# A change to a kernel

A Trainium2 kernel in raw Bass. Each change is traced through the code before it is run; then its result is given, and at the end why.

## The inputs

From the reference program:

~~~python
kernel_name = 'mk_prb_d1_jaxref_r8_b80a78'
~~~

The reference program's inputs, by name, type and shape:

~~~text
L0_attn_x: float32 [2, 2048, 128]
L0_attn_W_spin: float32 [128, 128]
L0_attn_b_spin: float32 [128]
L0_attn_W_global: float32 [128, 128]
L0_attn_W_J: float32 [128, 128]
L0_attn_beta: float32 [1]
L0_ffn_Wg: float32 [16, 128]
L0_ffn_bg: float32 [16]
L0_ffn_Wgu: float32 [16, 128, 256]
L0_ffn_bgu: float32 [16, 256]
L0_ffn_Wd: float32 [16, 128, 128]
L0_ffn_bd: float32 [16, 128]
~~~

## The kernel

This version passes the check below. Parts that the changes do not touch are left out, as marked.

~~~python
from contextlib import ExitStack
import concourse.bass as bass
from concourse import mybir
F32 = mybir.dt.float32
F32R = mybir.dt.float32r
BF16 = mybir.dt.bfloat16
U32 = mybir.dt.uint32
I32 = mybir.dt.int32
ALU = mybir.AluOpType
ACT = mybir.ActivationFunctionType
AX = mybir.AxisListType
P = 128
# ... lines 13 to 15 left out
def build(nc, x, W_spin, b_spin, W_global, W_J, beta, Wg, bg, Wgu, bgu, Wd, bd, out):
    NB, N, D = x.shape
    NE, _, F2 = Wgu.shape
    F = F2 // 2
    assert D == P and F == P and N == 2048 and NB == 2 and NE == 16
    TB = N // P
    NT = NB * TB
    CB = TB // 4
    NCH = NT // 4
    NSB = NCH
    STEPS = NSB * TB
    NSLOT_TILES = 2 * NT + NE
    NG = NSLOT_TILES // 4
    WC = F2 + D
    AC = D + NE
    SCALE = 1.0 / float(D) ** 0.5
# ... lines 32 to 34 left out
    MOE_AT = 5 * TB
    x_v = x.rearrange("b (p t) d -> b p t d", p=P)
    out_v = out.rearrange("b (p t) d -> b p t d", p=P)
    slots_x = nc.dram_tensor("slots_x", [NSLOT_TILES * P, D], F32, kind="Internal").ap()
    slots_y = nc.dram_tensor("slots_y", [NSLOT_TILES * P, D], F32, kind="Internal").ap()
    slots_x_v = slots_x.rearrange("(s p) d -> p s d", p=P)
    slots_y_v = slots_y.rearrange("(s p) d -> p s d", p=P)
    with ExitStack() as ctx:
        def sb(name, shape, dt=F32):
            return ctx.enter_context(nc.sbuf_tensor(name, shape, dt))
        def over(*groups):
            for group in groups[:-1]:
                with ExitStack() as turn:
                    yield [turn.enter_context(nc.sbuf_tensor(*t)) for t in group]
            yield [sb(*t) for t in groups[-1]]
# ... lines 50 to 56 stand in the diff
        (late,), (rows1,) = over((("late", [P, 2 * TB * D], F32),), (("rows1", [P, 2, TB, D], F32R),))
        rows = [sb("rows0", [P, 2, TB, D], F32R), rows1]
        gq = sb("gq", [P, 3, 2, 512], F32R)
        sl = sb("sl", [P, NT, AC])
        field, logit = sl[:, :, 0:D], sl[:, :, D:AC]
        (w3_st,), (ph,) = over((("w3_st", [P, 4, P], F32),), (("ph", [P, RING, 512], F32R),))
        (wg_f,), (pl,) = over((("wg_f", [NE, P], F32),), (("pl", [P, RING, 512], F32R),))
# ... lines 64 to 70 stand in the diff
        ident = sb("ident", [P, P])
        onesr = sb("onesr", [P, P], F32R)
        tri = sb("tri", [P, P], BF16)
        onesb = sb("onesb", [P, P], BF16)
# ... lines 75 to 78 left out
        AEh, AEl = sb("AEh", [P, NB, D + 2], F32R), sb("AEl", [P, NB, D], F32R)
# ... lines 80 to 83 left out
        stats = sb("stats", [P, NT, 6])
        mv = sb("mv", [P, NT, 2])
        rstd = sb("rstd", [P, NT])
        shift = sb("shift", [P, NT])
        epsc = sb("epsc", [P, 1])
        xsum = sb("xsum", [P, NB, CB + 1])
        mx4 = sb("mx4", [P, 4, 4])
        rden = sb("rden", [P, 4])
        w_slot = sb("w_slot", [P, NG, 4])
        warm = sb("warm", [P, 1])
        iot = sb("iot", [P, NSLOT_TILES], I32)
        mk = sb("mk", [P, 8, NT])
        w12 = sb("w12", [P, 2, NT])
        posu = sb("posu", [P, 2, NT], U32)
# ... lines 98 to 104 stand in the diff
        bufs = [late[:, 512 * k:512 * k + 512] for k in range(8)]
        KEY, OH1, OH2, TOT, INC, RANK = (w.rearrange("p (t e) -> p t e", t=NT) for w in bufs[0:6])
        MASK = bufs[6].rearrange("p (e t) -> p e t", e=NE)
        count_of = bufs[5][0:1, 0:NSLOT_TILES]
        small = bufs[7][:, 0:5 * NE].rearrange("p (k e) -> p k e", e=NE)
        rev, j128 = bufs[7][:, 5 * NE:6 * NE], bufs[7][:, 6 * NE:6 * NE + NT]
        def slot_hl(k):
            return tuple(w[:, k].rearrange("p (a b) -> p a b", a=4) for w in (ph, pl))
        slotT = [slot_hl(0), slot_hl(1)]
# ... lines 114 to 117 left out
        MX = PS[:, 4:6]
        O = PS[:, 6:8]
        T = MX
        ld_x = [sem(f"ld_x{c}") for c in range(NCH)]
        ld_w, ld_g, ld_o = sem("ld_w"), sem("ld_g"), sem("ld_o")
        ld_b, ld_e, ld_e0 = sem("ld_b"), sem("ld_e"), sem("ld_e0")
        consts, route_consts, zeroed = sem("consts"), sem("route_consts"), sem("zeroed")
        dchain = sem("dchain")
        dev_in, dev_out, rstd_ready = sem("dev_in"), sem("dev_out"), sem("rstd_ready")
        xn_ready = [sem(f"xn_ready{c}") for c in range(NCH)]
        folded, turned_w, w_out = sem("folded"), sem("turned_w"), sem("w_out")
        w_cut, bend_fill, bend_out = sem("w_cut"), sem("bend_fill"), sem("bend_out")
        h_fill, h_out, h_cut = sem("h_fill"), sem("h_out"), sem("h_cut")
        row_h, row_l = [sem("row_h0"), sem("row_h1")], [sem("row_l0"), sem("row_l1")]
        s_fill, s_hi, s_lo = sem("s_fill"), sem("s_hi"), sem("s_lo")
        exp_done, pv_done = sem("exp_done"), sem("pv_done")
        mx_fill, mx_free = sem("mx_fill"), sem("mx_free")
        nmz_ready, cr_done = sem("nmz_ready"), sem("cr_done")
        e_fill, e_free = sem("e_fill"), sem("e_free")
        mean_ready, grow_ready = sem("mean_ready"), sem("grow_ready")
        o_hi, o_lo = sem("o_hi"), sem("o_lo")
        tanh_ready = sem("tanh_ready")
        wfold, w_row, w_hi, w_lo = sem("wfold"), sem("w_row"), sem("w_hi"), sem("w_lo")
        b_one, bd_hi, bd_lo, wbd_clear, wbd_in = sem("b_one"), sem("bd_hi"), sem("bd_lo"), sem("wbd_clear"), sem("wbd_in")
        dlt, exp_dlt = sem("dlt"), sem("exp_dlt")
        oh_ready, routed, eid_ready, route_done = sem("oh_ready"), sem("routed"), sem("eid_ready"), sem("route_done")
        scat = [sem("scat0"), sem("scat1")]
        weights_in, w_kept, ones_in = sem("weights_in"), sem("w_kept"), sem("ones_in")
        route_dve, route_pool = sem("route_dve"), sem("route_pool")
        xg_in = [sem("xg_in0"), sem("xg_in1")]
        y_out = [sem("y_out0"), sem("y_out1")]
        t_fill, t_hi, t_lo = sem("t_fill"), sem("t_hi"), sem("t_lo")
# ... lines 150 to 157 stand in the diff
        GLOBAL_AT = {11: 0, 13: 1}
        COUNT_AT = {17: 0, 19: 1}
        def field_at(i):
            k, r = divmod(i - 24, TB)
            return (k, r // 2) if k >= 0 and r in (0, 2) and k not in (4, 7) else None
        def query_at(i):
            return i // TB + 2 if i % TB == 12 and i // TB + 2 < NSB else None
        s_order = [("T", 0), ("T", 1), ("T", 2), ("G", 0), ("T", 3), ("G", 1)]
        e_order = [("S", 0, h) for h in range(8)]
        for i in range(STEPS):
            if i == MOE_AT:
                e_order += [("F", 4, 0), ("F", 4, 1)]
            s_order.append(("X", i))
            if i in TURN_AT:
                s_order.append(("T", TURN_AT[i]))
# ... lines 173 to 178 left out
            if i in COUNT_AT:
                e_order.append(("R", COUNT_AT[i]))
            if field_at(i):
                e_order.append(("F", *field_at(i)))
# ... lines 183 to 190 stand in the diff
            return range(-(-4 * j // 3), -(-4 * (j + 1) // 3)) if j < 12 else ()
        def rows_fill(g):
            return g if isinstance(g, int) and g < 2 else 2 * g - 2
        def gated_fill(g):
            return g + NG if isinstance(g, int) and g >= NG - 2 else 2 * g + 3
        def bc(ap, shape, at):
            return ap.unsqueeze(at).broadcast_to(shape)
        def tiles4(ap):
            return ap.rearrange("p (a b) -> p a b", a=4)
        block = ctx.enter_context(nc.Block())
        @block.sync
        def _(sp):
            with nc.allow_non_contiguous_dma(reason="small vectors"):
                def load_x(c):
                    b, t = c // CB, 4 * (c % CB)
                    sp.dma_start(xn[:, 4 * c:4 * c + 4], x_v[b][:, t:t + 4]).then_inc(ld_x[c], 16)
                load_x(0)
                sp.dma_start(w3_st[:, 0], W_spin).then_inc(ld_w, 16)
                sp.dma_start(spinT[:, 0:1], b_spin.unsqueeze(1)).then_inc(ld_w, 16)
                sp.dma_start(w3_st[:, 1], W_J).then_inc(ld_w, 16)
                load_x(1)
                sp.dma_start(w3_st[0:NE, 3], Wg).then_inc(ld_g, 16)
                sp.dma_start(wg_f[:, 0:1], bg.unsqueeze(1)).then_inc(ld_g, 16)
                sp.dma_start(w3_st[:, 2], W_global).then_inc(ld_g, 16)
                load_x(2)
                load_x(3)
                sp.dma_start(betac[:], beta.partition_broadcast(P)).then_inc(ld_o, 16)
                for c in range(CB, NCH):
                    load_x(c)
                sp.dma_start(b_st[:, 0:F2], bgu).then_inc(ld_b, 16)
                sp.dma_start(b_st[:, F2:WC], bd).then_inc(ld_b, 16)
                sp.dma_start(w_f[:, :, 0:F2], Wgu.rearrange("e k n -> k e n")).then_inc(ld_e, 16)
                sp.dma_start(wgu0, Wgu[:, 0].partition_broadcast(P)).then_inc(ld_e0, 16)
                sp.dma_start(w_f[:, :, F2:WC], Wd.rearrange("e k n -> k e n")).then_inc(ld_e, 16)
# ... lines 225 to 231 stand in the diff
                sp.wait_ge(bd_hi, 1)
                sp.wait_ge(bd_lo, 1)
# ... lines 234 to 249 stand in the diff
                def results_out(g, u):
                    sp.wait_ge(y_ready, g - 1)
                    sp.dma_start(slots_y_v[:, bass.ds(4 * g - 8, 4)], xy[:, 2 + u]).then_inc(y_out[u], 16)
                rows_in(0, 0)
                rows_in(1, 1)
                with sp.Fori(1, NG // 2 - 1) as j:
                    for u in range(2):
                        rows_in(2 * j + u, u)
# ... lines 258 to 270 stand in the diff
        def _(pool):
            g = nc.gpsimd
            g.memset(ident[:], 0.0).then_inc(consts, 1)
            g.memset(epsc[:], EPS).then_inc(consts, 1)
            g.memset(bend[:, 0:1], 0.0).then_inc(consts, 1)
            pool.wait_ge(consts, 3)
            g.affine_select(out=ident[:], in_=ident[:], compare_op=ALU.not_equal, fill=1.0, base=0,
                            pattern=[[-1, P]], channel_multiplier=1).then_inc(consts, 1)
            g.memset(tri[:], 1.0).then_inc(consts, 1)
            pool.wait_ge(consts, 5)
            g.affine_select(out=tri[:], in_=tri[:], compare_op=ALU.is_gt, fill=0.0, base=0,
                            pattern=[[1, P]], channel_multiplier=-1).then_inc(consts, 1)
# ... lines 283 to 289 stand in the diff
            g.memset(AEh[0:1, :, D:D + 1].bitcast(F32), 1.0).then_inc(consts, 1)
            def rows_hi(c):
                g.tensor_copy(rows[c // CB][:, 0, 4 * (c % CB):4 * (c % CB) + 4], xn[:, 4 * c:4 * c + 4]).then_inc(row_h[c // CB], 1)
            def rows_lo(c):
                b, t = c // CB, 4 * (c % CB)
                g.tensor_tensor(rows[b][:, 1, t:t + 4], xn[:, 4 * c:4 * c + 4], rows[b][:, 0, t:t + 4].bitcast(F32),
                                ALU.subtract).then_inc(row_l[b], 1)
            def normalise(c):
                pool.wait_ge(rstd_ready, c + 1)
                for t in range(4 * c, 4 * c + 4):
                    ins = g.tensor_scalar(xn[:, t, 1:D], xn[:, t, 1:D], mv[:, t, 0:1], rstd[:, t:t + 1], ALU.subtract, ALU.mult)
                ins.then_inc(xn_ready[c], 1)
            def rows_in_two(c, n):
                pool.wait_ge(xn_ready[c], 1)
                rows_hi(c)
# ... lines 305 to 308 left out
            for c in range(CB):
# ... lines 310 to 313 left out
            for k in range(8):
                q = slice(k * NE // 8, (k + 1) * NE // 8)
                g.tensor_tensor(w_f[:, q, 0:F2], w_f[:, q, 0:F2], wgu0[:, q], ALU.subtract).then_inc(wfold, 1)
            pool.wait_ge(wfold, 8)
            g.memset(MASK, 1.0).then_inc(route_consts, 1)
            g.tensor_scalar(rev, iot[:, 0:NE], -1.0, float(NE), ALU.mult, ALU.add).then_inc(route_consts, 1)
            g.tensor_scalar(j128, iot[:, 0:NT], float(P), None, ALU.mult).then_inc(route_consts, 1)
# ... lines 321 to 323 left out
            for k in range(8):
# ... lines 325 to 327 left out
                g.tensor_tensor(wl[:, q], w_f[:, q], wh[:, q].bitcast(F32), ALU.subtract).then_inc(w_lo, 1)
            full, flat = [P, NT, NE], [P, NE, NT]
            for c in range(2):
                pool.wait_ge(route_dve, c + 1)
                g.tensor_tensor(KEY, KEY, bc(rev, full, 1), ALU.mult).then_inc(route_pool, 1)
            pool.wait_ge(route_dve, 3)
            g.tensor_tensor(ohb.rearrange("p (t e) -> p t e", t=NT), OH1, OH2, ALU.add).then_inc(oh_ready, 1)
            INC_E, TOT_E = (w.rearrange("p (e t) -> p e t", e=NE) for w in (bufs[4], bufs[3]))
            pool.wait_ge(route_dve, 4)
            g.tensor_tensor(INC_E, INC_E, TOT_E, ALU.subtract).then_inc(route_pool, 1)
            pool.wait_ge(route_dve, 5)
            pool.wait_ge(route_pool, 3)
            g.tensor_tensor(INC_E, INC_E, bc(small[:, 4], flat, 2), ALU.add).then_inc(route_pool, 1)
# ... lines 341 to 343 left out
            pool.wait_ge(zeroed, 16)
            pool.wait_ge(s_hi, s_no["T", NCH - 1] + 1)
            for c in range(2):
                if c:
                    pool.wait_ge(route_done, 1)
                    for k in range(CB, NCH):
                        t = 4 * (k - CB)
                        pool.wait_ge(row_h[1], k - CB + 1)
                        g.tensor_tensor(rows[1][:, 1, t:t + 4, 1:D], xn[:, TB + t:TB + t + 4, 1:D],
                                        rows[1][:, 0, t:t + 4, 1:D].bitcast(F32), ALU.subtract)
                    g.memset(rows[1][:, 0, :, 0:1].bitcast(F32), 1.0)
                    g.memset(rows[1][:, 1, :, 0:1].bitcast(F32), 0.0).then_inc(row_l[1], 1)
                    pool.wait_ge(scat[0], 16 * NT)
# ... lines 357 to 359 left out
                for t in range(NT):
                    pool.indirect_dma_start(slots_x, bass.IndirectOffsetOnAxis(ap=posu[:, c, t:t + 1], axis=0),
                                            xn[:, t], None).then_inc(scat[c], 16)
            def weights_out(n):
                u = n % 2
                pool.wait_ge(xg_in[u], 16 * (n // 2 + 1))
                g.tensor_copy(w_slot[:, n], xy[:, u, :, 0]).then_inc(w_kept, 1)
                pool.wait_ge(w_kept, n + 1)
                g.memset(xy[:, u, :, 0], 1.0).then_inc(ones_in, 1)
            weights_out(0)
# ... lines 370 to 396 stand in the diff
            def three(o, ah, al, bh, bl, start=True, stop=True):
                mm(o, ah, bh, start=start, stop=False)
                mm(o, ah, bl, start=False, stop=False)
# ... lines 400 to 405 left out
            def e_bank(*use):
                n = e_no[use]
# ... lines 408 to 410 left out
            def mx_bank(k, q):
                n = mx_no(k, q)
                if n >= 2:
                    before, use = divmod(n - 2, 17)
                    if use == 16:
                        pe.wait_ge(cr_done, before + 1)
# ... lines 417 to 419 left out
            pe.wait_ge(consts, 4)
# ... lines 421 to 425 left out
            turn(O[:, 0, 2 * P:3 * P], w3_st[:, 2], ident[:]).then_inc(turned_w, 1)
# ... lines 427 to 433 left out
            def queries(k):
                o = s_bank("G", k)
                b, c = k // CB, k % CB
                pe.wait_ge(s_lo, s_no["T", k] + 1)
# ... lines 438 to 461 left out
            def spins_and_logits(b, h):
                o = e_bank("S", b, h)
                pe.wait_ge(s_lo, s_no["T", CB * b + h // 2] + 1)
# ... lines 465 to 468 left out
                m.then_inc(e_fill, 1)
            for c in range(CB):
                pe.wait_ge(s_hi, s_no["T", c] + 1)
# ... lines 472 to 476 left out
                        spins_and_logits(0, 2 * c - 2 + a // 2)
            queries(1)
            pe.wait_ge(consts, 13)
# ... lines 480 to 485 stand in the diff
                o = s_bank("X", i)
                if j == 0:
                    pe.wait_ge(cr_done, k + 1)
                    if b and k == CB:
                        pe.wait_ge(s_lo, s_no["T", NCH - 1] + 1)
                three(o, xT[b][:, 0, j * P:(j + 1) * P], xT[b][:, 1, j * P:(j + 1) * P],
                      gq[:, k % 3, 0], gq[:, k % 3, 1]).then_inc(s_fill, 1)
            def values(i):
                k, j = divmod(i, TB)
                b = k // CB
                if j == 0 and k >= 2:
                    pe.wait_ge(o_lo, k - 1)
                if j == 0 and k in (5, 6):
                    pe.wait_ge(y_ready, NG)
                if k == 0 and j % 4 == 0:
                    pe.wait_ge(row_l[0], j // 4 + 1)
                if k == CB and j == 0:
                    pe.wait_ge(row_l[1], 1)
                pe.wait_ge(s_lo, s_no["X", i] + 1)
                m = three(O[:, k % 2], rows[b][:, 0, j], rows[b][:, 1, j], ph[:, i % RING], pl[:, i % RING],
                          start=j == 0, stop=j == TB - 1)
                m.then_inc(pv_done, 1)
            def global_row(b):
                o = e_bank("M", b)
                pe.wait_ge(mean_ready, b + 1)
                mm(o[:, 0:P], mean_bc[:], Cg[:], start=True, stop=True).then_inc(e_fill, 1)
            def count_pairs(k):
                o = e_bank("R", k)
                pe.wait_ge(oh_ready, 1)
                mm(o, (onesb, tri)[k][:], ohb, start=True, stop=True).then_inc(e_fill, 1)
            def fields(k, h):
                o = e_bank("F", k, h)
                b = k // CB
                pe.wait_ge(o_lo, k + 1)
                pe.wait_ge(grow_ready, b + 1)
                for a in range(2):
                    w, q = D + 2, slice((2 * h + a) * P, (2 * h + a + 1) * P)
                    mm(o[:, a * w:(a + 1) * w], oTh[:, q], AEh[:, b], start=True, stop=False)
                    mm(o[:, a * w:(a + 1) * w], oTl[:, q], AEh[:, b], start=False, stop=False)
                    m = mm(o[:, a * w:a * w + D], oTh[:, q], AEl[:, b], start=False, stop=True)
                m.then_inc(e_fill, 1)
            def step(i):
                k, j = divmod(i, TB)
# ... lines 529 to 533 left out
                if k + 1 < NSB:
                    for q in maxima_at(j):
                        maxima(k + 1, q, q // 4, q % 4)
                    if j == 13:
# ... lines 538 to 543 stand in the diff
                    global_row(GLOBAL_AT[i])
                if i in COUNT_AT:
                    count_pairs(COUNT_AT[i])
                if field_at(i):
                    fields(*field_at(i))
            for i in range(MOE_AT):
                step(i)
            wh2, wl2, wbd2 = (w[:].rearrange("p e n -> p (e n)") for w in (wh, wl, wbd))
            def experts_of(g, table, top):
                _, columns = nc.values_load_multi_w_load_instructions(
# ... lines 554 to 564 stand in the diff
                    cols = bass.ds(e, F2)
                    m = three(PS[:, 2 * u + a // 2, (a % 2) * F2:(a % 2 + 1) * F2], xh[:, a], xl[:, a], wh2[:, cols], wl2[:, cols])
                m.then_inc(gu_done, 1)
            def turn_gated(g, u, bank):
                pe.wait_ge(ga_ready, g + 1)
                for a in range(4):
                    m = turn(T[:, bank, a * P:(a + 1) * P], gu_sb[:, u, 1, a * P:(a + 1) * P], ident[:])
                m.then_inc(t_fill, 1)
            def down(u, at_w, at_b):
                gh, gl = gatedT[u]
                for a in range(4):
                    cols = bass.ds(at_w[a] + F2, D)
                    o = O[:, u, a * P:(a + 1) * P]
                    mm(o, onesr[:], wbd2[:, bass.ds(at_b[a], D)], start=True, stop=False)
                    m = three(o, gh[:, a], gl[:, a], wh2[:, cols], wl2[:, cols], start=False)
                m.then_inc(y_done, 1)
            TOP_W, TOP_B = (NE - 1) * WC, (NE - 1) * D
            def expert_step(g, u, rows=True, results=True):
                columns = experts_of(g, 0, TOP_W)
                if results:
                    down_w, down_b = experts_of(g - 2, 0, TOP_W), experts_of(g - 2, 1, TOP_B)
                pe.wait_ge(t_lo, rows_fill(g) + 1)
                if rows:
                    turn_slots(1 - u, 0, g + 2)
                gate_up(u, columns)
                turn_gated(g - 1, 1 - u, 1 if rows else 0)
# ... lines 591 to 607 stand in the diff
            expert_step(2, 0)
            expert_step(3, 1)
            with pe.Fori(2, NG // 2 - 1) as j:
                expert_step(2 * j, 0)
                expert_step(2 * j + 1, 1)
            expert_step(NG - 2, 0)
            expert_step(NG - 1, 1, rows=False)
            at_w, at_b = experts_of(NG - 2, 0, TOP_W), experts_of(NG - 2, 1, TOP_B)
            pe.wait_ge(t_lo, gated_fill(NG - 2) + 1)
            down(0, at_w, at_b)
            turn_gated(NG - 1, 1, 1)
            at_w, at_b = experts_of(NG - 1, 0, TOP_W), experts_of(NG - 1, 1, TOP_B)
            pe.wait_ge(t_lo, gated_fill(NG - 1) + 1)
            down(1, at_w, at_b)
            pe.wait_ge(up_ready, NG)
            for i in range(MOE_AT, STEPS):
# ... lines 624 to 626 left out
            fields(7, 0)
            fields(7, 1)
        @block.scalar
        def _(act):
            A = nc.scalar.activation
            def deviation(c):
                act.wait_ge(dev_in, c + 1)
                A(rstd[:, 4 * c:4 * c + 4], mv[:, 4 * c:4 * c + 4, 1], ACT.Sqrt, bias=epsc[:]).then_inc(dev_out, 1)
# ... lines 635 to 639 left out
            def tokens_hi(c):
                n, b = s_no["T", c], c // CB
                act.wait_ge(s_fill, n + 1)
                A(xT[b][:, 0, 512 * (c % CB):512 * (c % CB) + 512], S[:, n % 3], ACT.Identity,
                  accum_out=xsum[:, b, c % CB:c % CB + 1]).then_inc(s_hi, 1)
            def queries_hi(k):
                n = s_no["G", k]
                act.wait_ge(s_fill, n + 1)
                A(gq[:, k % 3, 0], S[:, n % 3], ACT.Copy).then_inc(s_hi, 1)
            def spins_out(b, h):
                act.wait_ge(e_fill, e_no["S", b, h] + 1)
                t = b * TB + 2 * h
                A(sl[:, t:t + 2], E[:, 0:2 * AC].rearrange("p (a n) -> p a n", a=2), ACT.Copy).then_inc(e_free, 1)
            act.wait_ge(consts, 3)
# ... lines 654 to 658 left out
            A(wglT[:], O[:, 0, 2 * P:3 * P], ACT.Copy).then_inc(w_out, 1)
            act.wait_ge(bend_fill, 1)
            A(bend[:, 1:P], O[:, 1, 1:P], ACT.Copy, scale=SCALE).then_inc(bend_out, 1)
# ... lines 662 to 667 left out
            A(Cg[:], O[:, 1, 2 * P:3 * P], ACT.Copy).then_inc(h_out, 1)
# ... lines 669 to 674 left out
            A(RGh[:], O[:, 0, 0:AC], ACT.Copy).then_inc(w_out, 1)
# ... lines 676 to 683 left out
            A(warm[:], epsc[:], ACT.Exp)
# ... lines 685 to 691 left out
            def exponent(i):
                n = s_no["X", i]
                act.wait_ge(s_fill, n + 1)
                A(S[:, n % 3], S[:, n % 3], ACT.Exp).then_inc(exp_done, 1)
            def prob_hi(i):
                n = s_no["X", i]
                if i >= RING:
                    act.wait_ge(pv_done, i - RING + 1)
                act.wait_ge(exp_done, i + 1)
                A(ph[:, i % RING], S[:, n % 3], ACT.Copy).then_inc(s_hi, 1)
            def shift_in(k):
                n = mx_no(k, 16)
                act.wait_ge(mx_fill, n + 1)
                A(gq[0:1, k % 3, 0], MX[0:1, n % 2], ACT.Copy).then_inc(cr_done, 1)
            def values_hi(k):
                if k == 0:
# ... lines 708 to 713 stand in the diff
                    act.wait_ge(ld_o, 16)
                A(field[:, 4 * k:4 * k + 4], field[:, 4 * k:4 * k + 4], ACT.Tanh, scale=betac[:]).then_inc(tanh_ready, 1)
            def step(i):
                k, j = divmod(i, TB)
# ... lines 718 to 723 left out
                if j == 13 and k + 1 < NSB:
                    shift_in(k + 1)
                if i in SPIN_AT:
                    spins_out(*SPIN_AT[i])
                if j == 2 and k and k != 5:
# ... lines 729 to 734 stand in the diff
                if 34 <= i < 38:
                    if i == 34:
                        act.wait_ge(route_done, 1)
                    c = i - 34
                    A(rows[1][:, 0, 4 * c:4 * c + 4, 1:D], xn[:, TB + 4 * c:TB + 4 * c + 4, 1:D], ACT.Copy).then_inc(row_h[1], 1)
            shift_in(0)
            spins_out(0, 6)
            spins_out(0, 7)
            normalise(7)
# ... lines 744 to 754 stand in the diff
                act.wait_ge(t_fill, n + 1)
                A(gatedT[u][0], tiles4(T[:, bank]), ACT.Copy).then_inc(t_hi, 1)
            def sigmoid_half(g, u):
                act.wait_ge(gate_ready, g + 1)
                if not (isinstance(g, int) and g == 0):
                    act.wait_ge(ga_ready, g)
                A(th[:], gu_sb[:, u, 0], ACT.Tanh, scale=ALPHA).then_inc(th_ready, 1)
            def y_copy(g, u):
                act.wait_ge(y_done, g + 1)
                if g >= 2:
                    act.wait_ge(y_out[u], 16 * (g // 2))
# ... lines 766 to 774 stand in the diff
                u, more = n % 2, int(n + 1 < NG)
                if more:
                    rows_hi(2 * n, 0, n + 1, 1 - u)
# ... lines 778 to 781 left out
            y_copy(NG - 2, 0)
            gated_hi(2 * NG - 1, 1, NG - 1, 1)
            y_copy(NG - 1, 1)
            for i in range(MOE_AT, STEPS):
# ... lines 786 to 789 left out
        def _(dve):
            v = nc.vector
            count = [0]
            def link(ins):
                count[0] += 1
                ins.then_inc(dchain, 1)
                dve.wait_ge(dchain, count[0])
            def sums(c, half):
                if half == 0:
                    dve.wait_ge(ld_x[c], 16)
# ... lines 800 to 817 left out
            def lo(use, dst, high):
                n = s_no[use]
                dve.wait_ge(s_hi, n + 1)
                v.tensor_tensor(dst, S[:, n % 3], high.bitcast(F32), ALU.subtract).then_inc(s_lo, 1)
# ... lines 822 to 835 left out
            def mean_step(b):
                dve.wait_ge(s_hi, s_no["T", CB * b + CB - 1] + 1)
                link(v.tensor_reduce(xsum[:, b, CB:CB + 1], xsum[:, b, 0:CB], AX.X, ALU.add))
                link(v.tensor_scalar(xsum[:, b, CB:CB + 1], xsum[:, b, CB:CB + 1], 1.0 / N, None, ALU.mult))
                v.tensor_scalar(mean_bc[:], ident[:], 0.0, xsum[:, b, CB:CB + 1], ALU.mult, ALU.add).then_inc(mean_ready, 1)
            def global_in(b):
                dve.wait_ge(e_fill, e_no["M", b] + 1)
                dve.wait_ge(w_cut, 1)
                v.tensor_tensor(grow[:, b], E[0:1, 0:P], brow[:], ALU.add).then_inc(e_free, 1)
                dve.wait_ge(e_free, e_no["M", b] + 1)
                link(v.tensor_copy(AEh[0:1, b, 0:D], grow[:, b]))
                v.tensor_tensor(AEl[0:1, b], grow[:, b], AEh[0:1, b, 0:D].bitcast(F32), ALU.subtract).then_inc(grow_ready, 1)
            def values_lo(k):
                dve.wait_ge(o_hi, k + 1)
                v.tensor_tensor(oTl[:], O[:, k % 2], oTh[:].bitcast(F32), ALU.subtract).then_inc(o_lo, 1)
            def combine(k, h):
                w = D + 2
                dve.wait_ge(e_fill, e_no["F", k, h] + 1)
                parts = E[:, 0:2 * w].rearrange("p (a n) -> p a n", a=2)
                link(v.reciprocal(rden[:, 2 * h:2 * h + 2], parts[:, :, D]))
                for a in range(2):
                    t = 4 * k + 2 * h + a
                    ins = v.scalar_tensor_tensor(out=field[:, t], in0=parts[:, a, 0:D], scalar=rden[:, 2 * h + a:2 * h + a + 1],
# ... lines 859 to 862 left out
            v.tensor_scalar(spinT[:, 1:P], w3_st[:, 0, 1:P], w3_st[:, 0, 0:1], None, ALU.subtract).then_inc(folded, 1)
            inverse(0)
            dve.wait_ge(ld_g, 48)
            v.tensor_scalar(wg_f[:, 1:P], w3_st[0:NE, 3, 1:P], w3_st[0:NE, 3, 0:1], None, ALU.subtract).then_inc(folded, 1)
# ... lines 867 to 877 left out
            v.tensor_tensor(Hl[:], O[:, 1, P:2 * P], Hh[:].bitcast(F32), ALU.subtract).then_inc(h_cut, 1)
# ... lines 879 to 885 left out
            for b in range(NB):
                ins = v.tensor_tensor(AEl[:, b], O[:, 0, 0:D], AEh[:, b, 0:D].bitcast(F32), ALU.subtract)
# ... lines 888 to 901 left out
            dve.wait_ge(consts, 13)
# ... lines 903 to 907 left out
            v.tensor_scalar(up_bias, up_bias, 1.0, None, ALU.add).then_inc(b_one, 1)
# ... lines 909 to 913 left out
            def route(piece):
                if piece == 0:
                    dve.wait_ge(e_free, e_no["S", 1, 7] + 1)
                    dve.wait_ge(route_consts, 4)
                    link(v.tensor_reduce(mk[:, 0], logit, AX.X, ALU.max))
                    v.tensor_tensor(KEY, logit, bc(mk[:, 0], full, 2), ALU.is_equal).then_inc(route_dve, 1)
# ... lines 920 to 924 left out
                elif piece == 2:
                    link(v.tensor_reduce(mk[:, 2], logit, AX.X, ALU.max))
                    v.tensor_tensor(KEY, logit, bc(mk[:, 2], full, 2), ALU.is_equal).then_inc(route_dve, 1)
                    v.tensor_tensor(mk[:, 4], mk[:, 2], mk[:, 0], ALU.subtract).then_inc(dlt, 1)
                elif piece == 3:
                    dve.wait_ge(route_pool, 2)
                    link(v.tensor_reduce(mk[:, 3], KEY, AX.X, ALU.max))
                    v.tensor_tensor(OH2, KEY, bc(mk[:, 3], full, 2), ALU.is_equal).then_inc(route_dve, 1)
# ... lines 933 to 937 left out
                elif piece == 5:
                    dve.wait_ge(e_fill, e_no["R", 0] + 1)
                    v.tensor_copy(TOT_E, E.rearrange("p (t e) -> p e t", t=NT)).then_inc(e_free, 1)
                    dve.wait_ge(e_free, e_no["R", 0] + 1)
                    link(v.tensor_tensor_scan(INC_F, bufs[6], TOT_F, 0.0, ALU.mult, ALU.add))
                    v.tensor_copy(small[:, 0], INC_E[:, :, NT - 1]).then_inc(route_dve, 1)
# ... lines 944 to 947 left out
                elif piece == 7:
                    link(v.memset(small[:, 2], 1.0))
                    link(v.tensor_tensor_scan(ends[:], small[:, 2], small[:, 1], 0.0, ALU.mult, ALU.add))
                    link(v.tensor_tensor(small[:, 3], ends[:], small[:, 1], ALU.subtract))
                    v.tensor_scalar(small[:, 4], small[:, 3], float(P), None, ALU.mult).then_inc(route_dve, 1)
                elif piece == 8:
                    dve.wait_ge(e_fill, e_no["R", 1] + 1)
                    dve.wait_ge(route_pool, 4)
                    v.tensor_tensor(RANK, E.rearrange("p (t e) -> p t e", t=NT), INC_E.rearrange("p e t -> p t e"),
                                    ALU.add).then_inc(e_free, 1)
                    dve.wait_ge(e_free, e_no["R", 1] + 1)
                    v.tensor_copy(small[:, 0], small[:, 1]).then_inc(route_dve, 1)
                elif piece in (9, 10):
                    c = piece - 9
                    dve.wait_ge(route_pool, 5 + c)
                    link(v.tensor_reduce(mk[:, 6], (KEY, TOT)[c], AX.X, ALU.add))
                    v.tensor_copy(posu[:, c], mk[:, 6]).then_inc(routed, 1)
                    dve.wait_ge(routed, c + 1)
                elif piece == 11:
                    link(v.tensor_tensor(at_or_after, bc(iot[0:1, :], size, 2), bc(ends[0:1, 0:NE - 1], size, 1), ALU.is_ge))
                elif piece == 12:
                    link(v.tensor_reduce(count_of, at_or_after, AX.X, ALU.add))
                    v.tensor_scalar(eid[:, 0], count_of, float(WC), None, ALU.mult)
                    v.tensor_scalar(eid[:, 1], count_of, float(D), None, ALU.mult).then_inc(eid_ready, 1)
                    dve.wait_ge(eid_ready, 1)
                    v.tensor_copy(small[:, 0], small[:, 1]).then_inc(route_done, 1)
# ... lines 974 to 988 stand in the diff
                        queries_lo(query_at(i - 1))
                if k + 1 < NSB:
                    for q in maxima_at(j):
# ... lines 992 to 1002 left out
                if i == 12:
                    mean_step(1)
                if i == 13:
# ... lines 1006 to 1011 stand in the diff
            dve.wait_ge(bd_hi, 1)
            v.tensor_tensor(bd_hl[1], b_st[:, F2:WC], bd_hl[0].bitcast(F32), ALU.subtract).then_inc(bd_lo, 1)
# ... lines 1014 to 1019 stand in the diff
                t3 = PS[:, 2 * u:2 * u + 2].rearrange("p b (a f s) -> p (b a) f s", a=2, s=2)
                gate, up = (gu_sb[:, u, s].rearrange("p (a f) -> p a f", a=4) for s in range(2))
                v.tensor_scalar(gate, t3[:, :, :, 0], LIMIT, 0.5, ALU.min, ALU.mult).then_inc(gate_ready, 1)
                v.tensor_scalar(up, t3[:, :, :, 1], 1.0 - LIMIT, 1.0 + LIMIT, ALU.max, ALU.min).then_inc(up_ready, 1)
            def gated(g, u):
                dve.wait_ge(th_ready, g + 1)
# ... lines 1026 to 1044 stand in the diff
                expert_step(2 * j, 0)
                expert_step(2 * j + 1, 1)
            expert_step(NG - 2, 0)
            expert_step(NG - 1, 1, rows=False)
            gated(NG - 1, 1)
            slot_lo(2 * NG - 1, 1, gatedT[1])
            for i in range(MOE_AT, STEPS):
                step(i)
            prob_lo(STEPS - 1)
# ... lines 1054 to 1061 stand in the diff
    import numpy as _np
    import concourse.bacc as _bacc
    from concourse import mybir as _mybir
    from concourse.bass_utils import run_bass_kernel_spmd as _run
# ... lines 1066 to 1076 left out
~~~

## The check

Each version is built for the chip and then run in the instruction-level simulator with its race detector on. The run must end, and the outputs must be finite and agree with the reference within bounds. A version can fail by a data race, a semaphore race, a deadlock, NaN or inf, wrong values, a read of memory that it has not written, or a refusal by the build. The simulator fills memory that was never written with NaN and refuses most reads of bytes that still belong to an earlier tile.

## Change 1, to the kernel above

~~~diff
--- before.py
+++ after.py
@@ -50,7 +50,7 @@
         def sem(name):
             return ctx.enter_context(nc.semaphore(name))
         xn = sb("xn", [P, NT, D])
-        (late_out,), (gu_sb, xy), (xT0,) = over((("late_out", [P, NSB - 2, 4, D], F32),),
+        (made, gy), (gu_sb, xy), (xT0,) = over((("made", [P, 6, 4, D], F32), ("gy", [P, 2, 4, D], F32)),
                                                 (("gu_sb", [P, 2, 2, 512], F32), ("xy", [P, 4, 4, D], F32)),
                                                 (("xT0", [P, 2, N], F32R),))
         xT = [xT0, sb("xT1", [P, 2, N], F32R)]
@@ -64,7 +64,7 @@
         wh = sb("wh", [P, NE, WC], F32R)
         (w_f,), (wl,) = over((("w_f", [P, NE, WC], F32),), (("wl", [P, NE, WC], F32R),))
         wbd = sb("wbd", [P, NE, D], F32R)
-        early_out = sb("early_out", [P, 2, 4, D])
+        xs = sb("xs", [P, 2, 4, D])
         oTh, oTl = sb("oTh", [P, 512], F32R), sb("oTl", [P, 512], F32R)
         nmz = sb("nmz", [P, 4, P])
         th = sb("th", [P, 512])
@@ -98,7 +98,7 @@
         ends = sb("ends", [P, NE])
         eid = sb("eid", [1, 2, NSLOT_TILES], I32)
         b_st = th[0:NE, 0:WC]
-        ohb = early_out[:, 1].rearrange("p a d -> p (a d)").bitcast(BF16)[:, 0:NT * NE]
+        ohb = xs[:, 1].rearrange("p a d -> p (a d)").bitcast(BF16)[:, 0:NT * NE]
         bd_hl = [oTh[0:NE, 0:D], oTl[0:NE, 0:D]]
         mean_bc = wglT
         wgu0 = late[:].rearrange("p (e n) -> p e n", e=NE)
@@ -150,8 +150,8 @@
         gu_done, y_done = sem("gu_done"), sem("y_done")
         gate_ready, up_ready, ga_ready = sem("gate_ready"), sem("up_ready"), sem("ga_ready")
         th_ready, au_ready, y_ready = sem("th_ready"), sem("au_ready"), sem("y_ready")
-        gat = [[sem(f"gat{c}{p}") for p in range(2)] for c in range(2)]
-        fin_ready = sem("fin_ready")
+        gat = [sem(f"gat{k}") for k in range(NSB)]
+        x_added, both_added, fin_ready = sem("x_added"), sem("both_added"), sem("fin_ready")
         stored = [sem("stored0"), sem("stored1")]
         TURN_AT = {i: 4 + i for i in range(4)}
         SPIN_AT = {2 + h: (1, h) for h in range(8)}
@@ -183,8 +183,6 @@
         e_order += [("F", 7, 0), ("F", 7, 1)]
         s_no = {u: n for n, u in enumerate(s_order)}
         e_no = {u: n for n, u in enumerate(e_order)}
-        def out_tokens(k):
-            return early_out[:, k] if k < 2 else late_out[:, k - 2]
         def mx_no(k, q):
             return k * 17 + q
         def maxima_at(j):
@@ -225,7 +223,7 @@
                 sp.wait_ge(consts, 10)
                 sp.dma_start(
                     slots_x.rearrange("(p r) d -> p (r d)", p=P).rearrange("p (a n) -> p a n", n=4 * D),
-                    bc(early_out[:, 0].rearrange("p a d -> p (a d)"), [P, NSLOT_TILES // 4, 4 * D], 1)).then_inc(zeroed, 16)
+                    bc(xs[:, 0].rearrange("p a d -> p (a d)"), [P, NSLOT_TILES // 4, 4 * D], 1)).then_inc(zeroed, 16)
                 sp.wait_ge(b_one, 1)
                 sp.wait_ge(wfold, 8)
                 sp.dma_start(w_f[0:1, :, 0:F2], b_st[:, 0:F2]).then_inc(w_row, 16)
@@ -234,16 +232,20 @@
                 sp.wait_ge(wbd_clear, 1)
                 sp.dma_start(wbd[0:1].bitcast(F32), bd_hl[0].bitcast(F32)).then_inc(wbd_in, 16)
                 sp.dma_start(wbd[1:2].bitcast(F32), bd_hl[1].bitcast(F32)).then_inc(wbd_in, 16)
+                def tokens_in(k):
+                    if k >= 2:
+                        sp.wait_ge(x_added, k - 1)
+                    sp.dma_start(xs[:, k % 2], x_v[k // CB][:, 4 * (k % CB):4 * (k % CB) + 4]).then_inc(ld_x[k], 16)
+                sp.wait_ge(zeroed, 16)
+                tokens_in(0)
+                sp.wait_ge(e_fill, e_no["R", 1] + 1)
+                for k in range(1, 5):
+                    tokens_in(k)
                 for c in range(2):
                     sp.wait_ge(scat[c], 16 * NT)
                 sp.wait_ge(s_fill, s_no["X", CB * TB - 1] + 1)
                 for u in range(2):
                     sp.dma_start(xy[:, u], slots_x_v[:, 4 * u:4 * u + 4]).then_inc(xg_in[u], 16)
-                def tokens_in(k):
-                    sp.dma_start(out_tokens(k), x_v[k // CB][:, 4 * (k % CB):4 * (k % CB) + 4]).then_inc(ld_x[k], 16)
-                sp.wait_ge(zeroed, 16)
-                tokens_in(0)
-                tokens_in(1)
                 def rows_in(g, u):
                     sp.wait_ge(t_fill, rows_fill(g) + 1)
                     sp.dma_start(xy[:, u], slots_x_v[:, bass.ds(4 * g + 8, 4)]).then_inc(xg_in[u], 16)
@@ -258,13 +260,13 @@
                         results_out(2 * j + u, u)
                 for g in range(NG - 2, NG + 2):
                     results_out(g, g % 2)
-                for u in range(2):
-                    sp.wait_ge(y_out[u], 16 * (NG // 2))
-                for k in range(2, NSB):
-                    tokens_in(k)
+                tokens_in(5)
+                tokens_in(6)
                 for k in range(NSB):
+                    if k == 4:
+                        tokens_in(7)
                     sp.wait_ge(fin_ready, k + 1)
-                    sp.dma_start(out_v[k // CB][:, 4 * (k % CB):4 * (k % CB) + 4], out_tokens(k)).then_inc(stored[k % 2], 16)
+                    sp.dma_start(out_v[k // CB][:, 4 * (k % CB):4 * (k % CB) + 4], made[:, k % 6]).then_inc(stored[k % 2], 16)
                 sp.wait_ge(stored[0], 16 * (NSB // 2))
                 sp.wait_ge(stored[1], 16 * (NSB // 2))
         @block.gpsimd
@@ -283,7 +285,7 @@
             g.memset(onesb[:], 1.0).then_inc(consts, 1)
             g.memset(onesr[:].bitcast(F32), 1.0).then_inc(consts, 1)
             g.iota(iot[:], [[1, NSLOT_TILES]], base=0, channel_multiplier=0).then_inc(consts, 1)
-            g.memset(early_out[:, 0], 0.0).then_inc(consts, 1)
+            g.memset(xs[:, 0], 0.0).then_inc(consts, 1)
             g.memset(nmz[:], 0.0).then_inc(consts, 1)
             g.memset(AEh[:, :, D:D + 2].bitcast(F32), 0.0).then_inc(consts, 1)
             pool.wait_ge(consts, 12)
@@ -370,27 +372,23 @@
             weights_out(1)
             for n in range(NG):
                 u = n % 2
+                if n + 2 < NG:
+                    weights_out(n + 2)
                 pool.wait_ge(up_ready, n + 1)
                 pool.wait_ge(gate_ready, n + 1)
                 g.tensor_tensor(gu_sb[:, u, 1], gu_sb[:, u, 1], gu_sb[:, u, 0], ALU.mult).then_inc(au_ready, 1)
-                if n + 2 < NG:
-                    weights_out(n + 2)
             pool.wait_ge(y_out[0], 16 * (NG // 2))
             pool.wait_ge(y_out[1], 16 * (NG // 2))
-            def gather(c, k):
-                if c == 0:
-                    pool.wait_ge(ld_x[k], 32)
-                else:
-                    pool.wait_ge(gat[0][k % 2], 64 * (k // 2 + 1))
-                for t in range(4):
-                    pool.indirect_dma_start(out_tokens(k)[:, t], None, slots_y,
-                                            bass.IndirectOffsetOnAxis(ap=posu[:, c, 4 * k + t:4 * k + t + 1], axis=0),
-                                            compute_op=ALU.add).then_inc(gat[c][k % 2], 16)
-            gather(0, 0)
             for k in range(NSB):
-                if k + 1 < NSB:
-                    gather(0, k + 1)
-                gather(1, k)
+                for c in range(2):
+                    if c and k >= 2:
+                        pool.wait_ge(both_added, k - 1)
+                    if c == 0 and k >= 6:
+                        pool.wait_ge(stored[k % 2], 16 * (k // 2 - 2))
+                    for t in range(4):
+                        pool.indirect_dma_start((made[:, k % 6], gy[:, k % 2])[c][:, t], None, slots_y,
+                                                bass.IndirectOffsetOnAxis(ap=posu[:, c, 4 * k + t:4 * k + t + 1], axis=0)
+                                                ).then_inc(gat[k], 16)
         @block.tensor
         def _(pe):
             mm, turn = nc.tensor.matmul, nc.tensor.transpose
@@ -480,6 +478,11 @@
             shift_row(0)
             spins_and_logits(0, 6)
             spins_and_logits(0, 7)
+            def turn_slots(u, bank, count):
+                pe.wait_ge(ones_in, count)
+                for a in range(4):
+                    m = turn(T[:, bank, a * P:(a + 1) * P], xy[:, u, a], ident[:])
+                m.then_inc(t_fill, 1)
             def score(i):
                 k, j = divmod(i, TB)
                 b = k // CB
@@ -538,6 +541,10 @@
                         shift_row(k + 1)
                 if i >= LAG and not MOE_AT <= i < MOE_AT + LAG:
                     values(i - LAG)
+                if i in (MOE_AT - 2, MOE_AT - 1):
+                    if i == MOE_AT - 2:
+                        pe.wait_ge(cr_done, MOE_AT // TB + 1)
+                    turn_slots(i % 2, i % 2, i % 2 + 1)
                 if i in SPIN_AT:
                     spins_and_logits(*SPIN_AT[i])
                 if i in GLOBAL_AT:
@@ -554,11 +561,6 @@
                     eid[0:1, table, bass.ds(4 * g, 4)], engines=(mybir.EngineType.PE,), min_val=0, max_val=top,
                     skip_runtime_bounds_check_because="the chip's own list of experts")
                 return columns
-            def turn_slots(u, bank, count):
-                pe.wait_ge(ones_in, count)
-                for a in range(4):
-                    m = turn(T[:, bank, a * P:(a + 1) * P], xy[:, u, a], ident[:])
-                m.then_inc(t_fill, 1)
             def gate_up(u, columns):
                 xh, xl = slotT[u]
                 for a, e in enumerate(columns):
@@ -591,17 +593,15 @@
                 if results:
                     down(u, down_w, down_b)
             values(MOE_AT - 2)
-            pe.wait_ge(cr_done, MOE_AT // TB + 1)
-            turn_slots(0, 0, 1)
-            turn_slots(1, 1, 2)
             values(MOE_AT - 1)
-            fields(4, 0)
+            pe.wait_ge(eid_ready, 1)
+            columns = experts_of(0, 0, TOP_W)
             pe.wait_ge(w_lo, 8)
             pe.wait_ge(wbd_in, 32)
-            pe.wait_ge(eid_ready, 1)
             pe.wait_ge(t_lo, rows_fill(0) + 1)
             pe.wait_ge(s_lo, s_no["X", MOE_AT - 1] + 1)
-            gate_up(0, experts_of(0, 0, TOP_W))
+            gate_up(0, columns)
+            fields(4, 0)
             fields(4, 1)
             pe.wait_ge(e_free, e_no["F", 4, 1] + 1)
             expert_step(1, 1, results=False)
@@ -708,6 +708,11 @@
                     act.wait_ge(wbd_in, 32)
                 act.wait_ge(pv_done, TB * (k + 1))
                 A(oTh[:], O[:, k % 2], ACT.Copy).then_inc(o_hi, 1)
+            def rows_hi(n, bank, g, u):
+                if not (isinstance(g, int) and g < 2):
+                    act.wait_ge(gu_done, g - 1)
+                act.wait_ge(t_fill, n + 1)
+                A(slotT[u][0], tiles4(T[:, bank]), ACT.Copy).then_inc(t_hi, 1)
             def squash(k):
                 act.wait_ge(e_free, e_no["F", k, 1] + 1)
                 if k == 0:
@@ -729,6 +734,9 @@
                     values_hi(k - 1)
                 if j == 12 and k and k != 5:
                     squash(k - 1)
+                if i in (MOE_AT - 2, MOE_AT - 1):
+                    act.wait_ge(pv_done, i - 1)
+                    rows_hi(i % 2, i % 2, i % 2, i % 2)
                 if i == 14:
                     act.wait_ge(dlt, 1)
                     A(mk[:, 5], mk[:, 4], ACT.Exp).then_inc(exp_dlt, 1)
@@ -744,11 +752,6 @@
             for i in range(MOE_AT):
                 step(i)
             values_hi(4)
-            def rows_hi(n, bank, g, u):
-                if not (isinstance(g, int) and g < 2):
-                    act.wait_ge(gu_done, g - 1)
-                act.wait_ge(t_fill, n + 1)
-                A(slotT[u][0], tiles4(T[:, bank]), ACT.Copy).then_inc(t_hi, 1)
             def gated_hi(n, bank, g, u):
                 if not (isinstance(g, int) and g < 2):
                     act.wait_ge(y_done, g - 1)
@@ -766,9 +769,6 @@
                 for a in range(4):
                     ins = A(xy[:, 2 + u, a], O[:, u, a * P:(a + 1) * P], ACT.Copy, scale=w_slot[:, g, a:a + 1])
                 ins.then_inc(y_ready, 1)
-            act.wait_ge(pv_done, MOE_AT)
-            rows_hi(0, 0, 0, 0)
-            rows_hi(1, 1, 1, 1)
             sigmoid_half(0, 0)
             squash(4)
             for n in range(1, NG):
@@ -974,15 +974,30 @@
             size = [1, NSLOT_TILES, NE - 1]
             at_or_after = late[0:1, 0:NSLOT_TILES * (NE - 1)].rearrange("p (t e) -> p t e", e=NE - 1)
             ROUTE_AT = {10: 0, 12: 1, 13: 2, 15: 3, 17: 4, 18: 5, 19: 6, 20: 7, 22: 8, 24: 9, 25: 10, 27: 11, 29: 12}
+            def slot_lo(n, bank, pair):
+                dve.wait_ge(t_hi, n + 1)
+                v.tensor_tensor(pair[1], tiles4(T[:, bank]), pair[0].bitcast(F32), ALU.subtract).then_inc(t_lo, 1)
+            def add_x(k):
+                dve.wait_ge(ld_x[k], 32)
+                dve.wait_ge(tanh_ready, k + 1)
+                f = field[:, 4 * k:4 * k + 4]
+                v.tensor_tensor(f, f, xs[:, k % 2], ALU.add).then_inc(x_added, 1)
+            def add_both(k):
+                dve.wait_ge(gat[k], 128)
+                v.tensor_tensor(made[:, k % 6], made[:, k % 6], gy[:, k % 2], ALU.add).then_inc(both_added, 1)
             def finish(k):
-                dve.wait_ge(gat[1][k % 2], 64 * (k // 2 + 1))
-                dve.wait_ge(tanh_ready, k + 1)
-                v.tensor_tensor(out_tokens(k), out_tokens(k), field[:, 4 * k:4 * k + 4], ALU.add).then_inc(fin_ready, 1)
-            FINISH_AT = {MOE_AT + 13 + 6 * k: k for k in range(6)}
+                dve.wait_ge(both_added, k + 1)
+                dve.wait_ge(x_added, k + 1)
+                v.tensor_tensor(made[:, k % 6], made[:, k % 6], field[:, 4 * k:4 * k + 4], ALU.add).then_inc(fin_ready, 1)
+            ADD_X_AT = {40: 0, 54: 1, 66: 2, 78: 3, 83: 4, 110: 5, 126: 6}
+            BOTH_AT = {MOE_AT + 10 + 6 * k: k for k in range(7)}
+            FINISH_AT = {MOE_AT + 11 + 6 * k: k for k in range(7)}
             def step(i):
                 k, j = divmod(i, TB)
                 if i and i != MOE_AT:
                     prob_lo(i - 1)
+                    if i == MOE_AT - 1:
+                        slot_lo(0, 0, slotT[0])
                     if i - 1 in TURN_AT:
                         tokens_lo(TURN_AT[i - 1])
                     if query_at(i - 1):
@@ -1006,6 +1021,10 @@
                     global_in(1)
                 if i in ROUTE_AT:
                     route(ROUTE_AT[i])
+                if i in ADD_X_AT:
+                    add_x(ADD_X_AT[i])
+                if i in BOTH_AT:
+                    add_both(BOTH_AT[i])
                 if i in FINISH_AT:
                     finish(FINISH_AT[i])
             v.tensor_copy(bd_hl[0], b_st[:, F2:WC]).then_inc(bd_hi, 1)
@@ -1014,6 +1033,7 @@
             for i in range(MOE_AT):
                 step(i)
             prob_lo(MOE_AT - 1)
+            slot_lo(1, 1, slotT[1])
             values_lo(4)
             def gate_up(g, u):
                 dve.wait_ge(gu_done, g + 1)
@@ -1026,19 +1046,14 @@
                 dve.wait_ge(au_ready, g + 1)
                 v.scalar_tensor_tensor(out=gu_sb[:, u, 1], in0=th[:], scalar=1.0, in1=gu_sb[:, u, 1],
                                        op0=ALU.add, op1=ALU.mult).then_inc(ga_ready, 1)
-            def slot_lo(n, bank, pair):
-                dve.wait_ge(t_hi, n + 1)
-                v.tensor_tensor(pair[1], tiles4(T[:, bank]), pair[0].bitcast(F32), ALU.subtract).then_inc(t_lo, 1)
             def expert_step(g, u, rows=True):
                 gated(g - 1, 1 - u)
                 if rows:
                     slot_lo(2 * g, 0, slotT[1 - u])
                 gate_up(g, u)
                 slot_lo(2 * g + (1 if rows else 0), 1 if rows else 0, gatedT[1 - u])
-            slot_lo(0, 0, slotT[0])
-            slot_lo(1, 1, slotT[1])
+            gate_up(0, 0)
             combine(4, 0)
-            gate_up(0, 0)
             combine(4, 1)
             expert_step(1, 1)
             with dve.Fori(1, NG // 2 - 1) as j:
@@ -1054,8 +1069,12 @@
             values_lo(7)
             combine(7, 0)
             combine(7, 1)
-            finish(6)
-            finish(7)
+            add_both(7)
+            dve.wait_ge(both_added, NSB)
+            dve.wait_ge(ld_x[7], 32)
+            link(v.tensor_tensor(made[:, 1], made[:, 1], xs[:, 1], ALU.add))
+            dve.wait_ge(tanh_ready, NSB)
+            v.tensor_tensor(made[:, 1], made[:, 1], field[:, NT - 4:NT], ALU.add).then_inc(fin_ready, 1)
 _INS = ["L0_attn_x", "L0_attn_W_spin", "L0_attn_b_spin", "L0_attn_W_global", "L0_attn_W_J", "L0_attn_beta",
         "L0_ffn_Wg", "L0_ffn_bg", "L0_ffn_Wgu", "L0_ffn_bgu", "L0_ffn_Wd", "L0_ffn_bd"]
 def kernel(**inputs):
~~~

### Trace

**Step 1. The hunks in order.**
1. `late_out` is replaced by `made` [P,6,4,D] plus `gy` [P,2,4,D], laid over `gu_sb`/`xy` and `xT0`.
2. `early_out` becomes `xs`. `ohb` moves to `xs[:, 1]`.
3. Semaphores: `gat` is one per k (8). `x_added` and `both_added` are new. `out_tokens` goes.
4. SP: `tokens_in(0..4)` moves before the `xy` loads and waits on `x_added`. `tokens_in(5..7)` come late, and stores read `made[:, k % 6]`.
5. Pool: the zero memset is renamed, `weights_out(n+2)` moves ahead of the `up_ready` wait, and gathers become plain writes into `made`/`gy`.
6. PE: `turn_slots` for groups 0 and 1 moves into steps 78 and 79. `gate_up(0)` comes before `fields(4, 0)`.
7. ACT: `rows_hi` 0 and 1 move into steps 78 and 79.
8. DVE: `slot_lo` 0 and 1 move up. `add_x`, `add_both`, a new `finish` and a new tail appear.

**Step 2. Layout.** `made` is 6·4·128·4 = 12288 bytes and `gy` is 4096, together 16384. `gu_sb` 8192 plus `xy` 8192 is 16384, and `xT0` is 2·2048·4 = 16384. The region does not grow. `made[0..3]` lies on `gu_sb`, `made[4]` and `made[5]` on `xy[0]` and `xy[1]`, and `gy` on `xy[2]` and `xy[3]`. `xs` has the size of `early_out`. Six more semaphores are added, and the printed list stays under the 256 on the core, of which some are reserved.

**Step 3. Can a gather overwrite expert data still in use?** The pool first waits `y_out[0]` and `y_out[1]` at 16·10 = 160, the totals of ten stores each. Every `y_copy` precedes its store, and behind `y_copy` stand `down`, the gated lows and `turn_gated`, the last readers of `gu_sb`. `xy[0]` and `xy[1]` were last read by `turn_slots`, earlier in the same chain. All rows of `slots_y` have landed too.

**Step 4. `xs` reuse.** `xs[0]` is memset and read by the zeroing DMA; `tokens_in(0)` follows `sp.wait_ge(zeroed, 16)`. `xs[1]` holds `ohb`, read by both `count_pairs`; `tokens_in(1)` follows `e_fill` at R,1. For k=2 the wait is `x_added` 1 (slot 0, reader `add_x(0)`), for k=4 it is 3 (reader `add_x(2)`), and for k=7 it is 6 (reader `add_x(5)`). Each wait counts exactly the last reader of its slot. The second increment of `ld_x[k]` is read as 32, the sum of both.

**Step 5. Can SP stall the machine?** SP is held until `x_added` 3, at DVE step 66, and only then reaches the `xy` loads. `add_x(0)` at 40 needs `squash(0)` at ACT step 28; `add_x(1)` at 54 needs step 44; `add_x(2)` at 66 needs step 60; `add_x(3)` at 78 needs step 76. None needs a later SP action, because SP issued the weight and bias loads earlier. PE first needs `xy` at 78, so no cycle forms. Late trips: `tokens_in(5)` needs `x_added` 4 (step 78), and `tokens_in(6)` needs 5 (step 83, where `squash(4)` runs in the expert part). `tokens_in(7)`, after stores 0 to 3, needs 6, given at step 110 after `squash(5)` at 108. `finish(3)` is at 109, and store 4 waits for `finish(4)` at 115.

**Step 6. Turns at 78 and 79.** `T` is `MX`, banks 4 and 5. The wait `cr_done` 6 covers `shift_in(0..5)`, the last being at ACT step 77, and the maxima of k=5 end before j=13. PE at 78 runs its lagged `values` first. The tail `values(MOE_AT - 2)` and `values(MOE_AT - 1)` imply LAG 2, so that is `values(76)`, giving `pv_done` 77. ACT at 78 waits `pv_done` 77, and at 79 waits 78. Both are reachable.

**Step 7. Is `slotT` free that early?** `slotT` is ring slots 0 and 1. The RING constant is left out. Two slots serve `slotT`, and the waits 77 and 78 fit RING 4, where slot 0 was last used by X76 and slot 1 by X77. With that size `prob_hi(78)` and `prob_hi(79)` use slots 2 and 3. `slot_lo(0)` waits `t_hi` 1, which ACT gives after `pv_done` 77. `slot_lo(1)` waits `t_hi` 2, after 78. The printed lines show no conflict, though the constant itself is unseen.

**Step 8. Removed ACT wait `pv_done` 80.** It also protected the gated slots. `values_hi(4)` waits `pv_done` TB·5 = 80 ahead of every `gated_hi`, and the low halves follow `t_hi`. The cover remains.

**Step 9. Order around `gate_up(0)`.** PE waits `eid_ready` before `experts_of`, then `w_lo`, `wbd_in`, `t_lo` 1 and `s_lo` X79, and writes banks 0 and 1. Is a bank shared with `fields(4, ·)`? `E` is outside banks 0 and 1, and `e_free` at F,4,1 is awaited before `expert_step(1)` writes banks 2 and 3. DVE runs `values_lo(4)`, `gate_up(0, 0)`, `combine(4, 0)`, `combine(4, 1)`, the same order in which PE produces them. ACT does `sigmoid_half(0, 0)` after `gate_ready` 1, then `squash(4)`.

**Step 10. `weights_out` moved up.** For n=0 it needs group 2 in `xy[0]`, loaded after `t_fill` 1 from step 78. For n=2 it needs `rows_in(2)`, thus the turn of group 2 in `expert_step(1)`, which precedes `gate_up(1)`; pool already saw `up_ready` 2. For n=17 the turn of group 17 precedes `gate_up(16)`, seen as `up_ready` 17. No wait points forward.

**Step 11. Gathers and sums.** Each `gat[k]` gets eight DMAs, 128, and `add_both` waits for all of them. `gy[k % 2]` is rewritten at k=2 after `both_added` 1, and at k=7 after 6, whose reader was `add_both(5)`. Both are exact. `finish(k)` waits `both_added` and `x_added` at k+1; at k=6, `add_x` and `add_both` stand at 126 and `finish` at 127. The tail for k=7 uses `made[:, 1]` and `xs[:, 1]`, which are 7 % 6 and 7 % 2, and the first add is linked before the second. Without `compute_op` the gathers overwrite, so `made` needs no initial value, and the sum is y1 + y2 + x + field.

**Step 12. Reuse of `made[0]` and `made[1]`.** Gather 6 waits `stored[0]` 16 and gather 7 waits `stored[1]` 16. Stores 0, 2 and 4 all increment `stored[0]`, and SP issues store 2 on `fin_ready` 3 alone. Can the 16 be met by a mix? The Trainium skill (DMA: Bandwidth & Descriptors) says that two DMAs in flight on one semaphore can fill a count before the first has landed. On silicon this is a real weakness. As for the detector, the version before had the same form: `finish(0)` waited `gat[1][0]` 64 while `gather(1, 2)`, gated only by `gat[0][0]` 128, could add to it. That version passed, which suggests that increments from one issuing queue are taken in order. The difference is that these stores are on the SP queue, so doubt remains. Store 0 is issued at step 91 and store 2 at 103, so in practice store 0 has long landed.

**Step 13. Weighing.** No certain fault was found: space, deadlock, values and initial writes all close. The riskiest new access is gather 6 into `made[:, 0]`, closed by `pool.wait_ge(stored[k % 2], 16 * (k // 2 - 2))`, with a shared-semaphore race as the leading alternative. Next is the unseen RING constant behind the early `slotT` write. The forecast is a pass.

Verdict before the run: it passes the check (chance of passing: 69 in 100).

### Result

The version failed with a semaphore race.

~~~text
SemaphoreRace: Pool (I-796) waits for semaphore $206 stored0 >= 16, which can be met by SP (I-171) (incremented it to 16) and also by SP (I-175) (incremented it to 32): on hardware the wait may pass after either.
~~~

## Trying a fix

Step 12 found it: `stored0` is `stored[0]`, SP I-171 is store 0 (to 16), I-175 store 2 (to 32), and Pool I-796 is the wait before gather 6. `stored[1]` repeats it with stores 1 and 3. Stores 0 and 1 need semaphores that no later store increments.

~~~diff
--- before.py
+++ after.py
@@ -153,5 +153,5 @@
         gat = [sem(f"gat{k}") for k in range(NSB)]
         x_added, both_added, fin_ready = sem("x_added"), sem("both_added"), sem("fin_ready")
-        stored = [sem("stored0"), sem("stored1")]
+        stored = [sem("stored0"), sem("stored1"), sem("stored2")]
         TURN_AT = {i: 4 + i for i in range(4)}
         SPIN_AT = {2 + h: (1, h) for h in range(8)}
@@ -267,7 +267,8 @@
                         tokens_in(7)
                     sp.wait_ge(fin_ready, k + 1)
-                    sp.dma_start(out_v[k // CB][:, 4 * (k % CB):4 * (k % CB) + 4], made[:, k % 6]).then_inc(stored[k % 2], 16)
-                sp.wait_ge(stored[0], 16 * (NSB // 2))
-                sp.wait_ge(stored[1], 16 * (NSB // 2))
+                    sp.dma_start(out_v[k // CB][:, 4 * (k % CB):4 * (k % CB) + 4], made[:, k % 6]).then_inc(stored[min(k, 2)], 16)
+                sp.wait_ge(stored[0], 16)
+                sp.wait_ge(stored[1], 16)
+                sp.wait_ge(stored[2], 16 * (NSB - 2))
         @block.gpsimd
         def _(pool):
~~~

Stores 0 and 1 alone now raise `stored[0]` and `stored[1]`, so the waits of gathers 6 and 7 for 16 have one source each. The other six stores reach 96 on `stored[2]`, which only the closing wait reads, as a total. One more semaphore should fit after number 206, and no wait gains a new dependency. The main risk is a second fault hidden behind the first, for instance around the shared `ld_x` counts or the early `slotT` writes. Chance of passing: 85 in 100.

The patched version passed the check.

The pass confirms that waits of 16 fed by one store each, on `stored[0]` and `stored[1]`, satisfy the check; the patched version was not run on a chip. The patch cures the fault for one more semaphore, and gives up no overlap. The cause's "need semaphores that no later store increments" is too strong: SP could instead wait for stores 0 and 1 to land before issuing stores 2 and 3, at the cost of that overlap.

## Why change 1 failed

The deciding rule is that, when several DMAs share a semaphore, a DMA's increment which a wait does not count is safe only when it is ordered after that wait, or after the increments that the wait does count. The Trainium skill (DMA: Bandwidth & Descriptors) gives the hardware reason: each of the 16 engines posts its own +1. Before the change every k had its own output tile, and SP read `stored` only as closing totals.

On a chip the early pass would let the gather overwrite `made[:, 0]` while store 0 still reads it. The page supports that harm; how often it would happen is not run.

The trace in hindsight. Step 12 went wrong. It quoted the right wait, cited the right rule and saw that store 2 needs only `fin_ready` 3, then set this aside. It reasoned from the old `gat[1][0]` wait that "increments from one issuing queue are taken in order". That was never checked: those DMAs were issued by the Pool, these by SP. The old code did not have the same form either. Its `gather(1, 2)` waited for `gat[0][0]` 128, which needs `gather(0, 2)`, and the Pool issued that after `gather(1, 0)`. All 16 engines post a completion for a Pool DMA, and each lands after that engine's earlier writes, so this wait put `gather(1, 2)` after the increments that `finish(0)` counted. Store 2 has no such wait. A pass of one pattern does not establish a rule for another queue. The DMA page says completion is not FIFO per issuing engine.

Step 12 also leaned on "in practice store 0 has long landed", reading steps 91 and 103. A time gap is no ordering. The printed lines show that SP has no wait on `stored[0]` until the closing 16·4 = 64, so the race could be seen before the run.

Step 13 repeated the error: it called gather 6 into `made[:, 0]` closed by that same wait and found no certain fault, though it named the shared-semaphore race as the leading alternative.

Step 7 took RING 4 as fitting, without a printed value. That was an assumption rather than a closed check. The pass of the patched version shows no fault there, but prints no value either.

To carry over. When a change adds a mid-stream wait on a semaphore that several DMAs share, check that no DMA which the wait does not count can start before the counted ones have landed or the waiter has passed. A gap in program steps, or another queue's accepted pattern, does not supply that order.
